# A change to a kernel

A Trainium2 kernel in raw Bass. Each change is traced through the code before it is run; then its result is given, and at the end why.

## The inputs

From the reference program:

~~~python
kernel_name = 'mk_sandwich_d1_jaxref_r2_2c6d74'
_drawn_inputs = setup_inputs
def setup_inputs(seed: int=0):
    np.random.seed(seed)
    _w = jnp.asarray
    def _L0_attn_setup():
        import jax, jax.numpy as jnp
        import numpy as np
        NUM_HEADS = 16
        key = jax.random.key(seed)
        ks = jax.random.split(key, 9)
        B, S, D = (2, 1024, 1024)
        scale = 1.0 / np.sqrt(D).astype(np.float32)
        x = jax.random.normal(ks[0], (B, S, D), jnp.float32)
        wq = jax.random.normal(ks[1], (D, D), jnp.float32) * scale
        wk = jax.random.normal(ks[2], (D, D), jnp.float32) * scale
        wv = jax.random.normal(ks[3], (D, D), jnp.float32) * scale
        wo = jax.random.normal(ks[4], (D, D), jnp.float32) * scale
        bq = jax.random.normal(ks[5], (D,), jnp.float32) * 0.02
        bk = jax.random.normal(ks[6], (D,), jnp.float32) * 0.02
        bv = jax.random.normal(ks[7], (D,), jnp.float32) * 0.02
        bo = jax.random.normal(ks[8], (D,), jnp.float32) * 0.02
        return {'x': x, 'wq': wq, 'bq': bq, 'wk': wk, 'bk': bk, 'wv': wv, 'bv': bv, 'wo': wo, 'bo': bo}
    _L0_attn_in = _L0_attn_setup()
    def _L0_ffn_setup():
        import jax, jax.numpy as jnp
        import numpy as np
        B, T, D = (4, 512, 1024)
        N, S, H = (8, 8, 8)
        ETA = 1.0
        key = jax.random.key(seed)
        ks = jax.random.split(key, 9)
        return {'x': jax.random.normal(ks[0], (B, T, D), jnp.float32), 'select_weight': jax.random.normal(ks[1], (N, D, S), jnp.float32) / D, 'select_mean_diff': jax.random.normal(ks[2], (N, D), jnp.float32) / D, 'imp_center': jax.random.normal(ks[3], (N,), jnp.float32), 'imp_slope': jax.random.normal(ks[4], (N,), jnp.float32) * 5.0, 'lora_update': jax.random.normal(ks[5], (N, D, H), jnp.float32) * 0.02, 'lora_degen': jax.random.normal(ks[6], (N, D, H), jnp.float32) * 0.02, 'bias_w': jax.random.normal(ks[7], (N, D), jnp.float32) * 0.02, 'debias_w': jax.random.normal(ks[8], (N, D), jnp.float32) * 0.02}
    _L0_ffn_in = _L0_ffn_setup()
    _d = {'L0_attn_x': _L0_attn_in['x'], 'L0_attn_wq': _L0_attn_in['wq'], 'L0_attn_bq': _L0_attn_in['bq'], 'L0_attn_wk': _L0_attn_in['wk'], 'L0_attn_bk': _L0_attn_in['bk'], 'L0_attn_wv': _L0_attn_in['wv'], 'L0_attn_bv': _L0_attn_in['bv'], 'L0_attn_wo': _L0_attn_in['wo'], 'L0_attn_bo': _L0_attn_in['bo'], 'L0_ffn_select_weight': _L0_ffn_in['select_weight'], 'L0_ffn_select_mean_diff': _L0_ffn_in['select_mean_diff'], 'L0_ffn_imp_center': _L0_ffn_in['imp_center'], 'L0_ffn_imp_slope': _L0_ffn_in['imp_slope'], 'L0_ffn_lora_update': _L0_ffn_in['lora_update'], 'L0_ffn_lora_degen': _L0_ffn_in['lora_degen'], 'L0_ffn_bias_w': _L0_ffn_in['bias_w'], 'L0_ffn_debias_w': _L0_ffn_in['debias_w']}
    _x0 = _d['L0_attn_x']
    _d['L0_attn_x'] = jax.random.normal(jax.random.fold_in(jax.random.key(seed), 1), (2, 2048, 1024), dtype=_x0.dtype)
    del _x0
    return _d
def setup_inputs(seed=0):
    import zlib
    import numpy as np
    out = dict(_drawn_inputs(seed))
    spreads = {}
    factors = {'L0_attn_bq': 4.513, 'L0_attn_bk': 8.0, 'L0_ffn_debias_w': 5.239}
    for name, (base, spread) in spreads.items():
        noise = np.random.default_rng([zlib.crc32(name.encode()), seed]).standard_normal(out[name].shape)
        drawn = base * np.exp(spread * noise) if base else spread * noise
        out[name] = jnp.asarray(drawn.astype(out[name].dtype))
    for name, factor in factors.items():
        out[name] = (out[name] * factor).astype(out[name].dtype)
    return out
~~~

## The kernel

This version passes the check below. Parts that the changes do not touch are left out, as marked.

~~~python
# ... lines 1 to 3 stand in the diff
ALU = mybir.AluOpType
ACT = mybir.ActivationFunctionType
F32 = mybir.dt.float32
F16 = mybir.dt.float16
BF16 = mybir.dt.bfloat16
AX_X = mybir.AxisListType.X
P = 128
B, S, D, H = 2, 2048, 1024, 16
HD = D // H
BH = B * H
KT = D // P
EPS = 1e-5
TOK = 512
SUB = TOK // P
NC = S // TOK
QT = S // P
# ... lines 20 to 26 stand in the diff
def project_phase(nc, x, w_qkv, b_cols, b_v, ident_in, q_scratch, k_scratch, v_scratch):
    with ExitStack() as ctx:
        sb = lambda name, shape, dt: ctx.enter_context(nc.sbuf_tensor(name, shape, dt))
        psum = lambda name, shape: ctx.enter_context(nc.psum_tensor(name, shape, F32))
        sem = lambda name: ctx.enter_context(nc.semaphore(name))
        NT = B * NC
        N_QK = 2 * D // P
        N_V = SUB * D // 512
        WRING = 3
        ident = sb("ident_a", [P, P], F32)
        bias_cols = sb("bias_cols", [P, N_QK], F32)
        bias_scaled = sb("bias_scaled", [P, N_QK], F32)
        bv_row = sb("bv_row", [P, D], F32)
        w_raw = sb("w_raw", [P, WRING, D], F32)
        w_hi = sb("w_hi", [P, 3, KT, D], F16)
        w_lo = sb("w_lo", [P, 3, KT, D], F16)
# ... lines 43 to 50 left out
        xt_hi = sb("xt_hi", [P, 2, KT, TOK], F16)
        xt_lo = sb("xt_lo", [P, 2, KT, TOK], F16)
        qk_full = sb("qk_full", [P, 4, TOK], F32)
        qk_split = sb("qk_split", [P, 4, 2, TOK], F16)
        v_full = sb("v_full", [P, 2, 512], F32)
        v_split = sb("v_split", [P, 2, H, 2, HD], F16)
        tr_ps = [psum(f"tr_ps{i}", [P, TOK]) for i in range(2)]
        qk_ps = [psum(f"qk_ps{i}", [P, TOK]) for i in range(4)]
        v_ps = [psum(f"v_ps{i}", [P, 512]) for i in range(2)]
        consts_loaded = sem("consts_loaded_a")
        set_done = sem("set_done_a")
# ... lines 62 to 95 left out
        block = ctx.enter_context(nc.Block())
        @block.sync
        def _(sp):
            sp.dma_start(x_in[:], x_view[0, 0]).then_inc(x_loaded, 16)
            sp.dma_start(ident[:], ident_in).then_inc(consts_loaded, 16)
# ... lines 101 to 132 left out
        def _(pool):
            nc.gpsimd.memset(eps[:], EPS).then_inc(set_done, 1)
            nc.gpsimd.memset(minus_half[:], -0.5).then_inc(set_done, 1)
            pool.wait_ge(set_done, 2)
# ... lines 137 to 140 left out
            def norm_scale(n):
                pool.wait_ge(moments_done, n + 1)
                nc.gpsimd.tensor_tensor(var_eps[:], moments[:, :, 1], eps[:], ALU.add).then_inc(var_done, 1)
# ... lines 144 to 152 left out
        def _(dve):
            dve.wait_ge(consts_loaded, 48)
            nc.vector.tensor_scalar(bias_scaled[:], bias_cols[:], QKV_SCALE, None, ALU.mult).then_inc(consts_scaled, 1)
            nc.vector.tensor_scalar(bv_row[:], bv_row[:], QKV_SCALE, None, ALU.mult).then_inc(consts_scaled, 1)
            def norm_stats(n):
                dve.wait_ge(x_loaded, 16 * n + 16)
                for s in range(SUB):
                    for h in range(2):
                        last = nc.vector.bn_stats(stats[:, s, h, :], x_in[:, s, h * 512:(h + 1) * 512])
                last.then_inc(stats_done, 1)
                dve.wait_ge(stats_done, 1)
                dve.sem_clear(stats_done)
                for s in range(SUB):
                    last = nc.vector.bn_aggr(moments[:, s, :], stats[:, s].rearrange("p h e -> p (h e)"))
                last.then_inc(moments_done, 1)
            def norm_apply(n):
# ... lines 169 to 171 left out
                for s in range(SUB):
                    nc.vector.tensor_scalar(x_norm[:, s, :], x_in[:, s, :], moments[:, s, 0:1], rstd[:, s:s + 1],
                                            ALU.subtract, ALU.mult).then_inc(x_norm_done, 1)
            def xt_low(n, b, k):
                dve.wait_ge(xt_hi_done, KT * n + k + 1)
                nc.vector.scalar_tensor_tensor(xt_lo[:, b, k, :], tr_ps[k % 2][:], X_SCALE, xt_hi[:, b, k, :],
                                               ALU.mult, ALU.subtract).then_inc(xt_lo_done, 1)
            def split_weight(m, k):
                n = m * KT + k
                dve.wait_ge(w_hi_done, n + 1)
                nc.vector.scalar_tensor_tensor(w_lo[:, m, k, :], w_raw[:, n % WRING, :], W_SCALE, w_hi[:, m, k, :],
                                               ALU.mult, ALU.subtract).then_inc(w_lo_done, 1)
            def step(n, c, b, first, last):
# ... lines 185 to 191 left out
                for j in range(N_QK):
# ... lines 193 to 195 left out
                    nc.vector.tensor_tensor(qk_split[:, j % 4, 1, :], qk_full[:, j % 4, :], qk_split[:, j % 4, 0, :],
                                            ALU.subtract).then_inc(qk_lo_done, 1)
# ... lines 198 to 204 left out
                def v_low(j):
# ... lines 206 to 208 left out
                    nc.vector.tensor_tensor(v_split[:, s % 2, heads, 1, :],
                                            v_full[:, j % 2, :].rearrange("p (h f) -> p h f", f=HD),
                                            v_split[:, s % 2, heads, 0, :], ALU.subtract).then_inc(v_lo_done, 1)
                for j in range(N_V):
# ... lines 213 to 216 left out
                    nc.vector.scalar_tensor_tensor(v_full[:, j % 2, :], v_ps[j % 2][:], PROJ_UNSCALE,
                                                   bv_row[:, half * 512:(half + 1) * 512],
                                                   ALU.mult, ALU.add).then_inc(v_full_done, 1)
# ... lines 220 to 225 left out
        def _(act):
            act.wait_ge(consts_scaled, 2)
            def xt_high(n, b, k):
                act.wait_ge(tr_done, KT * n + k + 1)
                nc.scalar.activation(xt_hi[:, b, k, :], tr_ps[k % 2][:], ACT.Copy, scale=X_SCALE).then_inc(
                    xt_hi_done, 1)
            def split_weight(m, k):
                n = m * KT + k
                act.wait_ge(w_loaded[n % WRING], 16 * (n // WRING + 1))
                nc.scalar.activation(w_hi[:, m, k, :], w_raw[:, n % WRING, :], ACT.Copy, scale=W_SCALE).then_inc(
                    w_hi_done, 1)
            def step(n, c, b, first, last):
# ... lines 238 to 242 left out
                for j in range(N_QK):
# ... lines 244 to 249 left out
                    nc.scalar.activation(qk_full[:, j % 4, :], qk_ps[j % 4][:], ACT.Identity,
                                         bias=bias_scaled[:, j:j + 1], scale=PROJ_UNSCALE).then_inc(qk_full_done, 1)
                    nc.scalar.activation(qk_split[:, j % 4, 0, :], qk_ps[j % 4][:], ACT.Identity,
                                         bias=bias_scaled[:, j:j + 1], scale=PROJ_UNSCALE).then_inc(qk_hi_done, 1)
                    if not last and j >= KT:
                        xt_high(n + 1, 1 - b, j - KT)
                for j in range(N_V):
# ... lines 257 to 261 left out
                    nc.scalar.activation(v_split[:, s % 2, heads, 0, :],
                                         v_full[:, j % 2, :].rearrange("p (h f) -> p h f", f=HD),
                                         ACT.Copy).then_inc(v_hi_done, 1)
            tiles(act, step)
        @block.tensor
        def _(pe):
            def transposes(n, k):
                if not isinstance(n, int) or n > 0 or k >= 2:
                    pe.wait_ge(xt_lo_done, KT * n + k - 1)
                for s in range(SUB):
                    last = nc.tensor.transpose(tr_ps[k % 2][:, s * P:(s + 1) * P], x_norm[:, s, k * P:(k + 1) * P],
                                               ident[:])
                last.then_inc(tr_done, 1)
            def step(n, c, b, first, last):
                if first:
# ... lines 277 to 281 left out
                for j in range(N_QK):
                    m, cols = j // KT, slice((j % KT) * P, (j % KT + 1) * P)
                    if first and j % KT == 0:
                        pe.wait_ge(w_lo_done, KT * (m + 1))
                    if not first or j >= 4:
                        pe.wait_ge(qk_hi_done, N_QK * n + j - 3)
                    for k in range(KT):
                        nc.tensor.matmul(qk_ps[j % 4][:], w_lo[:, m, k, cols], xt_hi[:, b, k, :], start=(k == 0),
                                         stop=False)
                        nc.tensor.matmul(qk_ps[j % 4][:], w_hi[:, m, k, cols], xt_lo[:, b, k, :], start=False,
                                         stop=False)
                        mm = nc.tensor.matmul(qk_ps[j % 4][:], w_hi[:, m, k, cols], xt_hi[:, b, k, :], start=False,
                                              stop=(k == KT - 1))
                    mm.then_inc(qk_ps_done, 1)
                    if not last and j >= KT:
                        if j == KT:
                            pe.wait_ge(x_norm_done, SUB * n + 2 * SUB)
                        transposes(n + 1, j - KT)
                if first:
                    pe.wait_ge(w_lo_done, 3 * KT)
                for j in range(N_V):
                    toks, cols = slice(j // 2 * P, (j // 2 + 1) * P), slice(j % 2 * 512, (j % 2 + 1) * 512)
                    if not first or j >= 2:
                        pe.wait_ge(v_full_done, N_V * n + j - 1)
                    for k in range(KT):
                        nc.tensor.matmul(v_ps[j % 2][:], xt_lo[:, b, k, toks], w_hi[:, 2, k, cols], start=(k == 0),
                                         stop=False)
                        nc.tensor.matmul(v_ps[j % 2][:], xt_hi[:, b, k, toks], w_lo[:, 2, k, cols], start=False,
                                         stop=False)
                        mm = nc.tensor.matmul(v_ps[j % 2][:], xt_hi[:, b, k, toks], w_hi[:, 2, k, cols], start=False,
# ... lines 312 to 397 stand in the diff
            sp.dma_start(ident[:], ident_in).then_inc(consts_loaded, 16)
# ... lines 399 to 653 stand in the diff
        sb = lambda name, shape, dt: ctx.enter_context(nc.sbuf_tensor(name, shape, dt))
        psum = lambda name, shape: ctx.enter_context(nc.psum_tensor(name, shape, F32))
        sem = lambda name: ctx.enter_context(nc.semaphore(name))
        NT = B * QT
        HALF = 512
        halves = [slice(0, HALF), slice(HALF, D)]
        SEL, LOW, DIF = slice(0, 64), slice(64, 128), slice(128, 136)
        ident = sb("ident_c", [P, P], F32)
        w_raw = sb("wo_raw", [P, 2, D], F32)
        w_hi = sb("wo_hi", [P, KT, D], F16)
        w_lo = sb("wo_lo", [P, KT, D], F16)
        bo_row = sb("bo_row", [P, D], F32)
        ffn_w = sb("ffn_w", [P, KT, FF], F32)
# ... lines 667 to 679 left out
        ot_hi = [sb(f"ot_hi{i}", [P, KT, P], F16) for i in range(2)]
        ot_lo = [sb(f"ot_lo{i}", [P, KT, P], F16) for i in range(2)]
# ... lines 682 to 710 left out
        set_done = sem("set_done_c")
# ... lines 712 to 763 left out
        block = ctx.enter_context(nc.Block())
        @block.sync
        def _(sp):
            def load(m, t, r):
                sp.dma_start(o_in[r][:].rearrange("p (h f) -> p h f", f=HD), o_view[r % 2, t]).then_inc(
                    tile_loaded[r], 16)
                sp.dma_start(x_in[r][:], x_view[r % 2, t]).then_inc(tile_loaded[r], 16)
            sp.dma_start(ident[:], ident_in).then_inc(consts_loaded, 16)
# ... lines 772 to 799 left out
        def _(pe):
            def transpose_attention(m, r):
                for h in range(2):
# ... lines 803 to 805 left out
                    for k in range(4):
                        at = slice((4 * h + k) * P, (4 * h + k + 1) * P)
                        tr = nc.tensor.transpose(ot_ps[h][:, k * P:(k + 1) * P], o_in[r][:, at], ident[:])
                    tr.then_inc(ot_ps_done, 1)
            def project(m, r, h):
# ... lines 811 to 814 left out
                for k in range(KT):
# ... lines 816 to 819 left out
                    mm = nc.tensor.matmul(proj_ps[h][:], ot_hi[r % 2][:, k, :], w_hi[:, k, halves[h]], start=False,
                                          stop=(k == KT - 1))
                mm.then_inc(proj_done, 1)
            def transpose_x2(m, r):
                pe.wait_ge(x2_done, m + 1)
                for h in range(2):
                    if h == 0 and (not isinstance(m, int) or m > 1):
                        pe.wait_ge(mixed_done, 2 * m - 2)
                    for k in range(4):
                        at = slice((4 * h + k) * P, (4 * h + k + 1) * P)
                        tr = nc.tensor.transpose(ffn_ps[h][:, k * P:(k + 1) * P], x2[r][:, at], ident[:])
                    tr.then_inc(x2t_ps_done, 1)
            def ffn_dots(m):
# ... lines 833 to 835 left out
                for k in range(KT):
                    mm = nc.tensor.matmul(dots_ps[:], x2t[:, k, :], ffn_w[:, k, :], start=(k == 0),
# ... lines 838 to 1094 left out
    q_scratch = nc.dram_tensor("q_scratch", (NC, BH, HD, 2, TOK), F16, kind="Internal").ap()
    k_scratch = nc.dram_tensor("k_scratch", (NC, BH, HD, 2, TOK), F16, kind="Internal").ap()
    v_scratch = nc.dram_tensor("v_scratch", (BH, P, QT, 2 * HD), F16, kind="Internal").ap()
# ... lines 1098 to 1101 left out
def kernel(L0_attn_x, L0_attn_wq, L0_attn_bq, L0_attn_wk, L0_attn_bk, L0_attn_wv, L0_attn_bv, L0_attn_wo, L0_attn_bo,
# ... lines 1103 to 1132 left out
    for name, array in arrays.items():
        array = np.ascontiguousarray(array)
        given[f"in_{name}"] = array
        aps.append(nc.dram_tensor(f"in_{name}", array.shape, mybir.dt.from_np(array.dtype), kind="ExternalInput").ap())
    aps.append(nc.dram_tensor("out", (B * S, D), F32, kind="ExternalOutput").ap())
# ... lines 1138 to 1140 left out
~~~

## The check

Each version is built for the chip and then run in the instruction-level simulator with its race detector on. The run must end, and the outputs must be finite and agree with the reference within bounds. A version can fail by a data race, a semaphore race, a deadlock, NaN or inf, wrong values, a read of memory that it has not written, or a refusal by the build. The simulator fills memory that was never written with NaN and refuses most reads of bytes that still belong to an earlier tile.

## Change 1, to the kernel above

~~~diff
--- before.py
+++ after.py
@@ -1,3 +1,4 @@
+import math
 from contextlib import ExitStack
 import concourse.bass as bass
 from concourse import mybir
@@ -20,7 +21,9 @@
 N_EXP, N_SEL, N_LOW = 8, 8, 8
 FF = N_EXP * N_SEL + N_EXP * N_LOW + N_EXP
 MIX = N_EXP * N_LOW + N_EXP
-X_SCALE, W_SCALE, QKV_SCALE, P_SCALE = 2.0 ** 4, 2.0 ** 8, 2.0 ** 3, 2.0 ** 15
+X_SCALE, W_SCALE, QKV_SCALE, P_SCALE = 2.0 ** 4, 2.0 ** 8, 2.0 ** 3, 2.0 ** 8
+LOG_P_SCALE = math.log(P_SCALE)
+MAX_SCALE = 2.0 ** 5
 PROJ_UNSCALE = QKV_SCALE / (X_SCALE * W_SCALE)
 SOFTMAX_SCALE = HD ** -0.5 / QKV_SCALE ** 2
 OUT_UNSCALE = 1.0 / (QKV_SCALE * W_SCALE)
@@ -312,86 +315,89 @@
                                               stop=(k == KT - 1))
                     mm.then_inc(v_ps_done, 1)
             tiles(pe, step)
-UNIT_KEYS = 8
-UNITS = []
-for t in range(QT):
-    cut = t + 1 if t < UNIT_KEYS else (t + 2) // 2
-    UNITS += [(t, k, n) for k, n in ((0, cut), (cut, t + 1 - cut)) if n]
-NU = len(UNITS)
-N_ONE = UNIT_KEYS
-N_TWO = QT - UNIT_KEYS
-GROUPS = []
-for u, (_, _, n) in enumerate(UNITS):
-    cut = n if n <= 4 else (n + 1) // 2
-    GROUPS += [(u, j, m) for j, m in ((0, cut), (cut, n - cut)) if m]
-NG = len(GROUPS)
-PT_SLOT = [2 * (u % 2) + (j > 0) for u, j, _ in GROUPS]
-UNIT_GROUPS = [[g for g in range(NG) if GROUPS[g][0] == u] for u in range(NU)]
+GQ = 4
+N_GROUPS = QT // GQ
+BANK = 512
+BANKS = []
+for g in range(N_GROUPS):
+    for kb in range(GQ * g + 1):
+        BANKS.append([(g, kb, GQ * g, 0)])
+    BANKS.append([(g, GQ * g + 1, GQ * g + 1, 0), (g, GQ * g + 3, GQ * g + 3, 3 * P)])
+    BANKS.append([(g, GQ * g + 2, GQ * g + 2, (1 - len(BANKS) % 2) * 2 * P)])
+NB = len(BANKS)
+NU = NB // 2
+FIRST_BANK = [min(b for b in range(NB) if BANKS[b][0][0] == g) for g in range(N_GROUPS)]
+LAST_BANK = [max(b for b in range(NB) if BANKS[b][0][0] == g) for g in range(N_GROUPS)]
+UNIT_COLS = [(BANKS[2 * u][0][3] if len(BANKS[2 * u]) == 1 else 0,
+              BANK + sum((GQ * g + GQ - t) * P for g, _, t, _ in BANKS[2 * u + 1])) for u in range(NU)]
+CHUNKS = [(t, k, min(GQ, t + 1 - k)) for t in range(QT) for k in range(0, t + 1, GQ)]
+N_CHUNKS = len(CHUNKS)
+CHUNK_SUM = [sum(c[2] for c in CHUNKS[:i + 1]) for i in range(N_CHUNKS)]
+CHUNK_UNIT = [(s - 1) * NU // CHUNK_SUM[-1] for s in CHUNK_SUM]
+LAST_CHUNK = [max(i for i in range(N_CHUNKS) if CHUNKS[i][0] // GQ == g) for g in range(N_GROUPS)]
+ROW_UNIT = [CHUNK_UNIT[i] + 1 for i in LAST_CHUNK]
+assert ROW_UNIT[-1] == NU and max(ROW_UNIT[:-1]) < NU
 HEAD_LOADS = 7
-MERGE = {"top": 2, "shrink": 4, "invert": 7, "scale": 9, "add": 16}
+SLOTS = 3
 def attend_phase(nc, q_scratch, k_scratch, v_scratch, o_scratch, ident_in, mask_in):
     with ExitStack() as ctx:
         sb = lambda name, shape, dt: ctx.enter_context(nc.sbuf_tensor(name, shape, dt))
         psum = lambda name, shape: ctx.enter_context(nc.psum_tensor(name, shape, F32))
         sem = lambda name: ctx.enter_context(nc.semaphore(name))
+        slots = range(SLOTS)
         ident = sb("ident_b", [P, P], F32)
-        ident16 = sb("ident16", [P, P], BF16)
+        ident_bf = sb("ident_bf", [P, P], BF16)
+        ident_f16 = sb("ident_f16", [P, P], F16)
         mask = sb("mask", [P, P], BF16)
-        q_hi2 = [sb(f"q_hi2_{i}", [P, S], F16) for i in range(2)]
-        q_lo2 = [sb(f"q_lo2_{i}", [P, S], F16) for i in range(2)]
-        k_both = [sb(f"k_both_{i}", [P, S], F16) for i in range(2)]
-        v_both = [sb(f"v_both_{i}", [P, QT, 2, HD], F16) for i in range(2)]
-        probs = [sb(f"probs{i}", [P, UNIT_KEYS * P], F32) for i in range(3)]
-        pt_hi = sb("pt_hi", [P, 4, 4 * P], F16)
-        pt_lo = sb("pt_lo", [P, 4, 4 * P], F16)
-        row_max = [sb(f"row_max{i}", [P, NU], F32) for i in range(2)]
-        neg_max = [sb(f"neg_max{i}", [P, NU], F32) for i in range(2)]
-        row_sum = [sb(f"row_sum{i}", [P, NU], F32) for i in range(2)]
-        o_unit = [sb(f"o_unit{i}", [P, NU, HD], F32) for i in range(2)]
-        o_head = [sb(f"o_head{i}", [P, QT, HD], F32) for i in range(2)]
-        neg_scale = sb("neg_scale", [P, 1], F32)
-        neg_top = sb("neg_top", [P, N_TWO], F32)
-        gap = sb("gap", [P, N_TWO, 2], F32)
-        shrink = sb("shrink", [P, N_TWO, 2], F32)
-        sum_part = sb("sum_part", [P, N_TWO, 2], F32)
-        sum_all = sb("sum_all", [P, QT], F32)
-        inv_sum = sb("inv_sum", [P, QT], F32)
-        weight = sb("weight", [P, NU], F32)
-        s_ps = [psum(f"s_ps{i}", [P, UNIT_KEYS * P]) for i in range(2)]
-        t_ps = [psum(f"t_ps{i}", [P, 4 * P]) for i in range(3)]
-        o_ps = psum("o_ps", [P, HD])
+        exp_bias = sb("exp_bias", [P, 1], F32)
+        q_hi2 = [sb(f"q_hi2_{i}", [P, S], F16) for i in slots]
+        k_both = [sb(f"k_both_{i}", [P, S], F16) for i in slots]
+        q_lo_max = [sb(f"q_lo_max_{i}", [P, S], F16) for i in slots]
+        k_hi_one = [sb(f"k_hi_one_{i}", [P, S], F16) for i in slots]
+        v_one = [sb(f"v_one_{i}", [P, QT, 2, HD + 2], F16) for i in slots]
+        probs = [sb(f"probs{i}", [P, 2 * BANK], F32) for i in range(3)]
+        p_hi = [sb(f"p_hi{i}", [P, 2 * BANK], F16) for i in range(3)]
+        p_lo = [sb(f"p_lo{i}", [P, 2 * BANK], F16) for i in range(3)]
+        chunk_max = sb("chunk_max", [P, N_GROUPS, GQ, N_GROUPS], F32)
+        group_max = sb("group_max", [P, N_GROUPS, GQ], F32)
+        max_cols = sb("max_cols", [P, GQ, HD + 1], F16)
+        zeros = sb("zeros", [P, BANK], F16)
+        inv_sum = sb("inv_sum", [P, GQ], F32)
+        o_head = [sb(f"o_head{i}", [P, QT, HD], F32) for i in slots]
+        st_ps = [psum(f"st_ps{i}", [P, 2 * BANK]) for i in range(2)]
+        max_ps = [psum(f"max_ps{i}", [P, BANK]) for i in range(2)]
+        row_ps = psum("row_ps", [P, BANK])
+        o_ps = psum("o_ps", [P, GQ, P])
         consts_loaded = sem("consts_loaded_b")
-        head_loaded = [sem(f"head_loaded{i}") for i in range(2)]
-        ident16_done = sem("ident16_done")
+        head_loaded = [sem(f"head_loaded{i}") for i in slots]
+        zero_done = sem("zero_done")
         set_done = sem("set_done_b")
-        s_done = sem("s_done")
-        max_done = sem("max_done")
-        neg_done = sem("neg_done")
+        chunk_ps_done = sem("chunk_ps_done")
+        chunk_done = sem("chunk_done")
+        group_max_done = sem("group_max_done")
+        max_cols_done = sem("max_cols_done")
+        row_ps_done = sem("row_ps_done")
+        row_done = sem("row_done")
+        st_done = sem("st_done")
         exp_done = sem("exp_done")
-        t_done = sem("t_done")
-        pt_hi_done = sem("pt_hi_done")
-        pt_lo_done = sem("pt_lo_done")
+        hi0_done = sem("hi0_done")
+        lo0_done = sem("lo0_done")
+        hi1_done = sem("hi1_done")
+        lo1_done = sem("lo1_done")
         pv_done = sem("pv_done")
-        o_unit_done = sem("o_unit_done")
-        top_done = sem("top_done")
-        gap_done = sem("gap_done")
-        shrink_done = sem("shrink_done")
-        part_done = sem("part_done")
-        sum_done = sem("sum_done")
         inv_done = sem("inv_done")
-        weight_done = sem("weight_done")
-        scaled_done = sem("scaled_done")
-        merged_done = sem("merged_done")
-        o_stored = [sem(f"o_stored{i}") for i in range(2)]
+        o_done = sem("o_done")
+        o_stored = [sem(f"o_stored{i}") for i in slots]
         def heads(eng, head):
             head(0, 0, 0, True, False)
-            with eng.Fori(0, BH // 2 - 1) as i:
-                head(2 * i + 1, 1, i, False, False)
-                head(2 * i + 2, 0, i + 1, False, False)
-            head(BH - 1, 1, BH // 2 - 1, False, True)
-        def t_bank(g):
-            u, j, _ = GROUPS[g]
-            return t_ps[2] if j else t_ps[u % 2]
+            with eng.Fori(0, (BH - 2) // SLOTS) as i:
+                head(3 * i + 1, 1, i, False, False)
+                head(3 * i + 2, 2, i, False, False)
+                head(3 * i + 3, 0, i + 1, False, False)
+            head(BH - 1, 1, BH // SLOTS, False, True)
+        def chunks(u):
+            return [i for i in range(N_CHUNKS) if CHUNK_UNIT[i] == u]
+        SETS = 4 * SLOTS + 5
         block = ctx.enter_context(nc.Block())
         @block.sync
         def _(sp):
@@ -399,255 +405,233 @@
             sp.dma_start(mask[:], mask_in).then_inc(consts_loaded, 16)
             def load(n, slot):
                 halves = (slice(0, HD), slice(HD, P))
-                for part, tile in ((0, q_hi2), (1, q_lo2)):
-                    for rows in halves:
-                        sp.dma_start(tile[slot][rows, :].rearrange("f (c n) -> f c n", c=NC),
-                                     q_scratch[:, n, :, part, :].rearrange("c f n -> f c n")).then_inc(
-                            head_loaded[slot], 16)
+                by_feature = lambda tile, rows: tile[slot][rows, :].rearrange("f (c n) -> f c n", c=NC)
+                q_part = lambda part: q_scratch[:, n, :, part, :].rearrange("c f n -> f c n")
+                k_part = lambda part: k_scratch[:, n, :, part, :].rearrange("c f n -> f c n")
                 for part, rows in enumerate(halves):
-                    sp.dma_start(k_both[slot][rows, :].rearrange("f (c n) -> f c n", c=NC),
-                                 k_scratch[:, n, :, part, :].rearrange("c f n -> f c n")).then_inc(
-                        head_loaded[slot], 16)
-                sp.dma_start(v_both[slot][:].rearrange("p t l f -> p (t l f)"),
-                             v_scratch[n].rearrange("p t e -> p (t e)")).then_inc(head_loaded[slot], 16)
+                    sp.dma_start(by_feature(q_hi2, rows), q_part(0)).then_inc(head_loaded[slot], 16)
+                    sp.dma_start(by_feature(k_both, rows), k_part(part)).then_inc(head_loaded[slot], 16)
+                sp.dma_start(by_feature(q_lo_max, halves[0]), q_part(1)).then_inc(head_loaded[slot], 16)
+                sp.dma_start(by_feature(k_hi_one, halves[0]), k_part(0)).then_inc(head_loaded[slot], 16)
+                sp.dma_start(v_one[slot][:, :, :, 0:HD], v_scratch[n].rearrange("p t (l f) -> p t l f", l=2)).then_inc(
+                    head_loaded[slot], 16)
             def store(n, slot):
-                sp.wait_ge(merged_done, 2 * n + 2)
+                sp.wait_ge(o_done, N_GROUPS * n + N_GROUPS)
                 sp.dma_start(o_scratch[n], o_head[slot][:].rearrange("p t f -> p (t f)")).then_inc(o_stored[slot], 16)
-            load(0, 0)
-            load(1, 1)
-            with sp.Fori(0, BH // 2 - 1) as i:
-                for slot in range(2):
-                    n = 2 * i + 2 + slot
-                    sp.wait_ge(pv_done, NU * n - NU)
-                    load(n, slot)
-                    store(n - 2, slot)
-            store(BH - 2, 0)
-            store(BH - 1, 1)
-            for slot in range(2):
-                sp.wait_ge(o_stored[slot], 16 * (BH // 2 + 1))
+            for n in range(SLOTS):
+                load(n, n)
+            store(0, 0)
+            load(SLOTS, 0)
+            with sp.Fori(0, (BH - 2) // SLOTS - 1) as i:
+                for r in range(SLOTS):
+                    store(3 * i + 1 + r, (1 + r) % SLOTS)
+                    load(3 * i + 1 + r + SLOTS, (1 + r) % SLOTS)
+            for n in range(BH - 4, BH):
+                store(n, n % SLOTS)
+                if n + SLOTS < BH:
+                    load(n + SLOTS, n % SLOTS)
+            for slot in slots:
+                sp.wait_ge(o_stored[slot], 16 * (len(range(slot, BH, SLOTS)) + 1))
         @block.tensor
         def _(pe):
-            def scores(u, n, slot, use):
-                t, k0, blocks = UNITS[u]
-                if u == 0:
+            def chunk_scores(i, n, slot, use):
+                t, k0, blocks = CHUNKS[i]
+                if i == 0:
                     pe.wait_ge(head_loaded[slot], 16 * HEAD_LOADS * use + 16 * HEAD_LOADS)
-                for j in range(0, blocks, 4):
-                    w = min(4, blocks - j) * P
-                    keys = slice((k0 + j) * P, (k0 + j) * P + w)
-                    dst = s_ps[u % 2][:, j * P:j * P + w]
-                    diagonal = k0 + j + w // P == t + 1
-                    nc.tensor.matmul(dst, q_lo2[slot][:, t * P:(t + 1) * P], k_both[slot][:, keys], start=True,
-                                     stop=False)
-                    mm = nc.tensor.matmul(dst, q_hi2[slot][:, t * P:(t + 1) * P], k_both[slot][:, keys], start=False,
-                                          stop=not diagonal)
-                    if diagonal:
-                        mm = nc.tensor.matmul(dst[:, w - P:w], ident16[:], mask[:], start=False, stop=True)
-                mm.then_inc(s_done, 1)
-            def transposes(g, n):
-                u, j, blocks = GROUPS[g]
-                if j == 0:
-                    pe.wait_ge(exp_done, NU * n + u + 1)
-                before = [x for x in range(NG) if t_bank(x) is t_bank(g)]
-                back = max([x for x in before if x < g], default=before[-1] - NG)
-                if not isinstance(n, int) or NG * n + back >= 0:
-                    pe.wait_ge(pt_lo_done, NG * n + back + 1)
-                for i in range(blocks):
-                    tr = nc.tensor.transpose(t_bank(g)[:, i * P:(i + 1) * P],
-                                             probs[u % 3][:, (j + i) * P:(j + i + 1) * P], ident[:])
-                tr.then_inc(t_done, 1)
-            def times_v(u, n, slot):
-                t, k0, blocks = UNITS[u]
-                if not isinstance(n, int) or NU * n + u > 0:
-                    pe.wait_ge(o_unit_done, NU * n + u)
-                for g in UNIT_GROUPS[u]:
-                    _, j, count = GROUPS[g]
-                    pe.wait_ge(pt_lo_done, NG * n + g + 1)
-                    for i in range(count):
-                        at = slice(i * P, (i + 1) * P)
-                        kb = k0 + j + i
-                        nc.tensor.matmul(o_ps[:], pt_lo[:, PT_SLOT[g], at], v_both[slot][:, kb, 0, :], start=(j + i == 0),
-                                         stop=False)
-                        nc.tensor.matmul(o_ps[:], pt_hi[:, PT_SLOT[g], at], v_both[slot][:, kb, 1, :], start=False,
-                                         stop=False)
-                        mm = nc.tensor.matmul(o_ps[:], pt_hi[:, PT_SLOT[g], at], v_both[slot][:, kb, 0, :], start=False,
-                                              stop=(j + i == blocks - 1))
+                if not isinstance(n, int) or N_CHUNKS * n + i >= 2:
+                    pe.wait_ge(chunk_done, N_CHUNKS * n + i - 1)
+                w = blocks * P
+                diagonal = k0 + blocks == t + 1
+                mm = nc.tensor.matmul(max_ps[i % 2][:, 0:w], q_hi2[slot][:, t * P:(t + 1) * P],
+                                      k_both[slot][:, k0 * P:k0 * P + w], start=True, stop=not diagonal)
+                if diagonal:
+                    mm = nc.tensor.matmul(max_ps[i % 2][:, w - P:w], ident_bf[:], mask[:], start=False, stop=True)
+                mm.then_inc(chunk_ps_done, 1)
+            def max_row(g, n):
+                pe.wait_ge(max_cols_done, N_GROUPS * n + g + 1)
+                if not isinstance(n, int) or N_GROUPS * n + g > 0:
+                    pe.wait_ge(row_done, N_GROUPS * n + g)
+                for b in range(GQ):
+                    mm = nc.tensor.matmul(row_ps[0:HD + 1, b * P:(b + 1) * P], max_cols[:, b, :], ident_f16[:],
+                                          start=True, stop=True)
+                mm.then_inc(row_ps_done, 1)
+            def scores(u, n, slot):
+                if not isinstance(n, int) or NU * n + u >= 2:
+                    pe.wait_ge(exp_done, NU * n + u - 1)
+                for b in (2 * u, 2 * u + 1):
+                    if b in FIRST_BANK:
+                        pe.wait_ge(row_done, N_GROUPS * n + BANKS[b][0][0] + 1)
+                    for g, kb, t, at in BANKS[b]:
+                        w = (GQ * g + GQ - t) * P
+                        at += b % 2 * BANK
+                        keys, queries = slice(kb * P, (kb + 1) * P), slice(t * P, t * P + w)
+                        dst = st_ps[u % 2][:, at:at + w]
+                        nc.tensor.matmul(dst, k_hi_one[slot][:, keys], q_lo_max[slot][:, queries], start=True, stop=False)
+                        mm = nc.tensor.matmul(dst, k_both[slot][:, keys], q_hi2[slot][:, queries], start=False,
+                                              stop=(kb != t))
+                        if kb == t:
+                            mm = nc.tensor.matmul(dst[:, 0:P], mask[:], ident_bf[:], start=False, stop=True)
+                mm.then_inc(st_done, 1)
+            def times_v(b, n, slot):
+                u = b // 2
+                pe.wait_ge((lo0_done, lo1_done)[b % 2], NU * n + u + 1)
+                first = b in FIRST_BANK
+                if first and (not isinstance(n, int) or N_GROUPS * n + BANKS[b][0][0] > 0):
+                    pe.wait_ge(o_done, N_GROUPS * n + BANKS[b][0][0])
+                if first:
+                    nc.tensor.matmul(o_ps[:], zeros[:, 0:P], zeros[:], start=True, stop=False)
+                for g, kb, t0, at in BANKS[b]:
+                    at += b % 2 * BANK
+                    for t in range(t0, GQ * g + GQ):
+                        rows = slice(at + (t - t0) * P, at + (t - t0 + 1) * P)
+                        dst = o_ps[:, t % GQ, 0:HD + 1]
+                        nc.tensor.matmul(dst, p_lo[u % 3][:, rows], v_one[slot][:, kb, 0, 0:HD + 1], start=False, stop=False)
+                        nc.tensor.matmul(dst, p_hi[u % 3][:, rows], v_one[slot][:, kb, 1, 0:HD + 1], start=False, stop=False)
+                        mm = nc.tensor.matmul(dst, p_hi[u % 3][:, rows], v_one[slot][:, kb, 0, 0:HD + 1], start=False,
+                                              stop=(b == LAST_BANK[g] and t == GQ * g + GQ - 1))
                 mm.then_inc(pv_done, 1)
             def head(n, slot, use, first, last):
-                if first:
-                    scores(0, n, slot, use)
-                    scores(1, n, slot, use)
+                after, before = (slot + 1) % SLOTS, (slot + 2) % SLOTS
                 for u in range(NU):
-                    transposes(UNIT_GROUPS[u][0], n)
-                    if u + 2 < NU:
-                        scores(u + 2, n, slot, use)
-                    elif not last:
-                        scores(u + 2 - NU, n + 1, 1 - slot, use + slot)
-                    for g in UNIT_GROUPS[u][1:]:
-                        transposes(g, n)
-                    if u >= 1:
-                        times_v(u - 1, n, slot)
+                    scores(u, n, slot)
+                    if u >= 2:
+                        times_v(2 * u - 4, n, slot)
                     elif not first:
-                        times_v(NU - 1, n - 1, 1 - slot)
+                        times_v(2 * u - 4 + NB, n - 1, before)
+                    if u == 0:
+                        max_row(N_GROUPS - 1, n)
+                    if not last:
+                        for g in range(N_GROUPS):
+                            if ROW_UNIT[g] == u:
+                                max_row(g, n + 1)
+                        for i in chunks(u):
+                            chunk_scores(i, n + 1, after, use + (slot == SLOTS - 1))
+                    if u >= 2:
+                        times_v(2 * u - 3, n, slot)
+                    elif not first:
+                        times_v(2 * u - 3 + NB, n - 1, before)
                 if last:
-                    times_v(NU - 1, n, slot)
+                    for b in range(NB - 4, NB):
+                        times_v(b, n, slot)
             pe.wait_ge(consts_loaded, 32)
-            pe.wait_ge(ident16_done, 1)
+            pe.wait_ge(set_done, SETS)
+            for i in range(N_CHUNKS):
+                chunk_scores(i, 0, 0, 0)
+                for g in range(N_GROUPS - 1):
+                    if i == LAST_CHUNK[g] + 1:
+                        max_row(g, 0)
             heads(pe, head)
         @block.vector
         def _(dve):
+            for i in slots:
+                nc.vector.memset(q_lo_max[i][HD:P, :], 0.0).then_inc(set_done, 1)
+                nc.vector.memset(k_hi_one[i][HD:P, :], 0.0).then_inc(zero_done, 1)
+                nc.vector.memset(v_one[i][:, :, 0, HD:HD + 1], 1.0).then_inc(set_done, 1)
+                nc.vector.memset(v_one[i][:, :, 1, HD:HD + 1], 0.0).then_inc(set_done, 1)
+            dve.wait_ge(zero_done, SLOTS)
+            for i in slots:
+                nc.vector.memset(k_hi_one[i][HD:HD + 1, :], MAX_SCALE).then_inc(set_done, 1)
+            nc.vector.memset(max_cols[:], 0.0).then_inc(set_done, 1)
+            nc.vector.memset(zeros[:], 0.0).then_inc(set_done, 1)
+            nc.vector.memset(exp_bias[:], LOG_P_SCALE).then_inc(set_done, 1)
             dve.wait_ge(consts_loaded, 32)
-            nc.vector.tensor_copy(ident16[:], ident[:]).then_inc(ident16_done, 1)
-            def maximum(u, n, slot):
-                dve.wait_ge(s_done, NU * n + u + 1)
-                nc.vector.tensor_reduce(row_max[slot][:, u:u + 1], s_ps[u % 2][:, 0:UNITS[u][2] * P], AX_X,
-                                        ALU.max).then_inc(max_done, 1)
-            def low_part(g, n):
-                dve.wait_ge(pt_hi_done, NG * n + g + 1)
-                w = GROUPS[g][2] * P
-                nc.vector.scalar_tensor_tensor(pt_lo[:, PT_SLOT[g], 0:w], t_bank(g)[:, 0:w], P_SCALE, pt_hi[:, PT_SLOT[g], 0:w],
-                                               ALU.mult, ALU.subtract).then_inc(pt_lo_done, 1)
-            def merge_top(n, slot):
-                dve.wait_ge(neg_done, NU * n + NU)
-                nm = neg_max[slot][:, N_ONE:NU].rearrange("p (t h) -> p t h", h=2)
-                nc.vector.tensor_tensor(neg_top[:], nm[:, :, 0], nm[:, :, 1], ALU.min).then_inc(top_done, 1)
-            def invert(n):
-                dve.wait_ge(sum_done, 2 * n + 2)
-                nc.vector.reciprocal(inv_sum[:], sum_all[:]).then_inc(inv_done, 1)
+            nc.vector.tensor_copy(ident_bf[:], ident[:]).then_inc(set_done, 1)
+            nc.vector.tensor_copy(ident_f16[:], ident[:]).then_inc(set_done, 1)
+            dve.wait_ge(set_done, SETS)
+            def maxima(i, n):
+                t, k0, blocks = CHUNKS[i]
+                dve.wait_ge(chunk_ps_done, N_CHUNKS * n + i + 1)
+                nc.vector.tensor_reduce(chunk_max[:, t // GQ, t % GQ, k0 // GQ:k0 // GQ + 1], max_ps[i % 2][:, 0:blocks * P],
+                                        AX_X, ALU.max).then_inc(chunk_done, 1)
+                g = t // GQ
+                if i == LAST_CHUNK[g]:
+                    dve.wait_ge(chunk_done, N_CHUNKS * n + i + 1)
+                    nc.vector.tensor_reduce(group_max[:, g, :], chunk_max[:, g, :, 0:g + 1], AX_X, ALU.max).then_inc(
+                        group_max_done, 1)
+                    dve.wait_ge(group_max_done, N_GROUPS * n + g + 1)
+                    if not isinstance(n, int) or N_GROUPS * n + g > 0:
+                        dve.wait_ge(row_ps_done, N_GROUPS * n + g)
+                    nc.vector.tensor_scalar(max_cols[:, :, HD], group_max[:, g, :], -1.0 / MAX_SCALE, None,
+                                            ALU.mult).then_inc(max_cols_done, 1)
+            def split_bank1(u, n):
+                cols = slice(BANK, UNIT_COLS[u][1])
+                dve.wait_ge(exp_done, NU * n + u + 1)
+                if not isinstance(n, int) or NU * n + u >= 3:
+                    dve.wait_ge(pv_done, NB * n + 2 * u - 4)
+                nc.vector.tensor_copy(p_hi[u % 3][:, cols], probs[u % 3][:, cols]).then_inc(hi1_done, 1)
+                dve.wait_ge(hi1_done, NU * n + u + 1)
+                nc.vector.tensor_tensor(p_lo[u % 3][:, cols], probs[u % 3][:, cols], p_hi[u % 3][:, cols],
+                                        ALU.subtract).then_inc(lo1_done, 1)
+            def output(g, n, slot, use):
+                dve.wait_ge(pv_done, NB * n + LAST_BANK[g] + 1)
+                nc.vector.reciprocal(inv_sum[:], o_ps[:, :, HD]).then_inc(inv_done, 1)
+                dve.wait_ge(inv_done, N_GROUPS * n + g + 1)
+                if g == 0:
+                    dve.wait_ge(o_stored[slot], 16 * use + 16)
+                nc.vector.tensor_tensor(o_head[slot][:, GQ * g:GQ * g + GQ, :], o_ps[:, :, 0:HD],
+                                        inv_sum[:].unsqueeze(2).broadcast_to([P, GQ, HD]), ALU.mult).then_inc(o_done, 1)
             def head(n, slot, use, first, last):
-                if first:
-                    maximum(0, n, slot)
-                    maximum(1, n, slot)
                 for u in range(NU):
-                    low_part(UNIT_GROUPS[u][0], n)
-                    if u + 2 < NU:
-                        maximum(u + 2, n, slot)
-                    elif not last:
-                        maximum(u + 2 - NU, n + 1, 1 - slot)
-                    for g in UNIT_GROUPS[u][1:]:
-                        low_part(g, n)
-                    if u == MERGE["top"] and not first:
-                        merge_top(n - 1, 1 - slot)
-                    if u == MERGE["invert"] and not first:
-                        invert(n - 1)
+                    if not last:
+                        for i in chunks(u):
+                            maxima(i, n + 1)
+                    split_bank1(u, n)
+                    for g in range(N_GROUPS):
+                        if LAST_BANK[g] // 2 + 2 == u:
+                            output(g, n, slot, use)
+                        if LAST_BANK[g] // 2 + 2 == u + NU and not first:
+                            output(g, n - 1, (slot + 2) % SLOTS, use - (slot == 0))
                 if last:
-                    merge_top(n, slot)
-                    invert(n)
+                    output(N_GROUPS - 1, n, slot, use)
+            for i in range(N_CHUNKS):
+                maxima(i, 0)
             heads(dve, head)
         @block.scalar
         def _(act):
-            def exponentials(u, n, slot):
-                act.wait_ge(neg_done, NU * n + u + 1)
-                if u == 0 and (not isinstance(n, int) or n >= 2):
-                    act.wait_ge(merged_done, 2 * n - 2)
-                w = UNITS[u][2] * P
-                nc.scalar.activation(probs[u % 3][:, 0:w], s_ps[u % 2][:, 0:w], ACT.Exp, bias=neg_max[slot][:, u:u + 1],
-                                     scale=SOFTMAX_SCALE, accum_out=row_sum[slot][:, u:u + 1]).then_inc(exp_done, 1)
-            def high_part(g, n):
-                act.wait_ge(t_done, NG * n + g + 1)
-                w = GROUPS[g][2] * P
-                nc.scalar.activation(pt_hi[:, PT_SLOT[g], 0:w], t_bank(g)[:, 0:w], ACT.Copy, scale=P_SCALE).then_inc(
-                    pt_hi_done, 1)
-            def output(u, n, slot):
-                act.wait_ge(pv_done, NU * n + u + 1)
-                nc.scalar.activation(o_unit[slot][:, u, :], o_ps[:], ACT.Copy, scale=1.0 / P_SCALE).then_inc(
-                    o_unit_done, 1)
-            def shrink_factors(n):
-                act.wait_ge(gap_done, n + 1)
-                nc.scalar.activation(shrink[:], gap[:], ACT.Exp).then_inc(shrink_done, 1)
+            act.wait_ge(set_done, SETS)
+            def max_row(g, n, slot):
+                act.wait_ge(row_ps_done, N_GROUPS * n + g + 1)
+                nc.scalar.activation(q_lo_max[slot][HD:HD + 1, g * BANK:(g + 1) * BANK], row_ps[HD:HD + 1, :],
+                                     ACT.Copy).then_inc(row_done, 1)
+            def exponentials(u, n):
+                act.wait_ge(st_done, NU * n + u + 1)
+                if not isinstance(n, int) or NU * n + u >= 3:
+                    act.wait_ge(lo0_done, NU * n + u - 2)
+                    act.wait_ge(lo1_done, NU * n + u - 2)
+                cols = slice(*UNIT_COLS[u])
+                nc.scalar.activation(probs[u % 3][:, cols], st_ps[u % 2][:, cols], ACT.Exp, bias=exp_bias[:],
+                                     scale=SOFTMAX_SCALE).then_inc(exp_done, 1)
+            def high_bank0(u, n):
+                act.wait_ge(exp_done, NU * n + u + 1)
+                if not isinstance(n, int) or NU * n + u >= 3:
+                    act.wait_ge(pv_done, NB * n + 2 * u - 4)
+                cols = slice(UNIT_COLS[u][0], BANK)
+                nc.scalar.activation(p_hi[u % 3][:, cols], probs[u % 3][:, cols], ACT.Copy).then_inc(hi0_done, 1)
             def head(n, slot, use, first, last):
-                if first:
-                    exponentials(0, n, slot)
                 for u in range(NU):
-                    if u >= 2:
-                        output(u - 2, n, slot)
-                    elif not first:
-                        output(NU - 2 + u, n - 1, 1 - slot)
-                    high_part(UNIT_GROUPS[u][0], n)
-                    if u + 1 < NU:
-                        exponentials(u + 1, n, slot)
-                    elif not last:
-                        exponentials(0, n + 1, 1 - slot)
-                    for g in UNIT_GROUPS[u][1:]:
-                        high_part(g, n)
-                    if u == MERGE["shrink"] and not first:
-                        shrink_factors(n - 1)
-                if last:
-                    output(NU - 2, n, slot)
-                    output(NU - 1, n, slot)
-                    shrink_factors(n)
+                    exponentials(u, n)
+                    high_bank0(u, n)
+                    if u == 0:
+                        max_row(N_GROUPS - 1, n, slot)
+                    if not last:
+                        for g in range(N_GROUPS):
+                            if ROW_UNIT[g] == u:
+                                max_row(g, n + 1, (slot + 1) % SLOTS)
+            for g in range(N_GROUPS - 1):
+                max_row(g, 0, 0)
             heads(act, head)
         @block.gpsimd
         def _(pool):
-            nc.gpsimd.memset(neg_scale[:], -SOFTMAX_SCALE).then_inc(set_done, 1)
-            pool.wait_ge(set_done, 1)
-            for slot in range(2):
+            for slot in slots:
                 pool.sem_inc(o_stored[slot], 16)
-            def negate(u, n, slot):
-                pool.wait_ge(max_done, NU * n + u + 1)
-                nc.gpsimd.tensor_tensor(neg_max[slot][:, u:u + 1], row_max[slot][:, u:u + 1], neg_scale[:],
-                                        ALU.mult).then_inc(neg_done, 1)
-            pairs = lambda x: x[:, N_ONE:NU].rearrange("p (t h) -> p t h", h=2)
-            def merge_gap(n, slot):
-                pool.wait_ge(top_done, n + 1)
-                nc.gpsimd.tensor_tensor(gap[:], neg_top[:].unsqueeze(2).broadcast_to([P, N_TWO, 2]),
-                                        pairs(neg_max[slot]), ALU.subtract).then_inc(gap_done, 1)
-            def merge_part(n, slot):
-                pool.wait_ge(shrink_done, n + 1)
-                nc.gpsimd.tensor_tensor(sum_part[:], shrink[:], pairs(row_sum[slot]), ALU.mult).then_inc(part_done, 1)
-            def merge_sum(n, slot):
-                pool.wait_ge(part_done, n + 1)
-                nc.gpsimd.tensor_tensor(sum_all[:, N_ONE:QT], sum_part[:, :, 0], sum_part[:, :, 1],
-                                        ALU.add).then_inc(sum_done, 1)
-                nc.gpsimd.tensor_copy(sum_all[:, 0:N_ONE], row_sum[slot][:, 0:N_ONE]).then_inc(sum_done, 1)
-            def merge_weight(n, slot):
-                pool.wait_ge(inv_done, n + 1)
-                nc.gpsimd.tensor_tensor(pairs(weight), shrink[:],
-                                        inv_sum[:, N_ONE:QT].unsqueeze(2).broadcast_to([P, N_TWO, 2]),
-                                        ALU.mult).then_inc(weight_done, 1)
-                nc.gpsimd.tensor_copy(weight[:, 0:N_ONE], inv_sum[:, 0:N_ONE]).then_inc(weight_done, 1)
-            def merge_scale(n, slot, use, piece):
-                at = slice(4 * piece, 4 * piece + 4)
-                if piece == 0:
-                    pool.wait_ge(weight_done, 2 * n + 2)
-                    pool.wait_ge(o_unit_done, NU * n + NU)
-                    pool.wait_ge(o_stored[slot], 16 * use + 16)
-                out = o_head[slot][:, at, :] if 4 * piece < N_ONE else o_unit[slot][:, at, :]
-                nc.gpsimd.tensor_tensor(out, o_unit[slot][:, at, :], weight[:, at].unsqueeze(2).broadcast_to([P, 4, HD]),
-                                        ALU.mult).then_inc(scaled_done, 1)
-            def merge_add(n, slot, piece):
-                if piece == 0:
-                    pool.wait_ge(scaled_done, NU // 4 * n + NU // 4)
-                both = o_unit[slot][:, N_ONE + 8 * piece:N_ONE + 8 * piece + 8, :].rearrange(
-                    "p (t h) f -> p t h f", h=2)
-                nc.gpsimd.tensor_tensor(o_head[slot][:, N_ONE + 4 * piece:N_ONE + 4 * piece + 4, :], both[:, :, 0],
-                                        both[:, :, 1], ALU.add).then_inc(merged_done, 1)
-            def merge_step(u, n, slot, use):
-                if u == MERGE["top"] + 1:
-                    merge_gap(n, slot)
-                if u == MERGE["shrink"] + 1:
-                    merge_part(n, slot)
-                if u == MERGE["shrink"] + 2:
-                    merge_sum(n, slot)
-                if u == MERGE["invert"] + 1:
-                    merge_weight(n, slot)
-                if 0 <= u - MERGE["scale"] < NU // 4:
-                    merge_scale(n, slot, use, u - MERGE["scale"])
-                if 0 <= u - MERGE["add"] < 2:
-                    merge_add(n, slot, u - MERGE["add"])
+            def low_bank0(u, n):
+                pool.wait_ge(hi0_done, NU * n + u + 1)
+                cols = slice(UNIT_COLS[u][0], BANK)
+                nc.gpsimd.tensor_tensor(p_lo[u % 3][:, cols], probs[u % 3][:, cols], p_hi[u % 3][:, cols],
+                                        ALU.subtract).then_inc(lo0_done, 1)
             def head(n, slot, use, first, last):
-                if first:
-                    negate(0, n, slot)
-                    negate(1, n, slot)
                 for u in range(NU):
-                    if u + 2 < NU:
-                        negate(u + 2, n, slot)
-                    elif not last:
-                        negate(u + 2 - NU, n + 1, 1 - slot)
-                    if not first:
-                        merge_step(u, n - 1, 1 - slot, use - 1 + slot)
-                if last:
-                    for u in range(NU):
-                        merge_step(u, n, slot, use)
+                    low_bank0(u, n)
             heads(pool, head)
 def finish_phase(nc, x, o_scratch, wo, b_o, ident_in, ffn_in, ffn_probe, ffn_mix, own_in, rank_in, center, slope, out):
     with ExitStack() as ctx:
~~~

### Trace

1. Hunks.
- Hunk 1: imports `math`.
- Hunk 2: `P_SCALE` becomes 2^8; adds `LOG_P_SCALE` and `MAX_SCALE` = 32.
- Hunk 3: new tables (`BANKS`, `UNIT_COLS`, `CHUNKS`, `ROW_UNIT`), `SLOTS` = 3, new SBUF tensors, PSUM `st_ps` (2×2 banks), `max_ps` (2), `row_ps`, `o_ps`, new semaphores, `heads` over three slots, `SETS` = 17.
- Hunk 4: new sync load/store order; PE `chunk_scores`, `max_row`, `scores`, `times_v`; DVE memsets, `maxima`, `split_bank1`, `output`; ACT `max_row`, `exponentials`, `high_bank0`; Pool `low_bank0`.

2. Tables. Group g has 4g+3 banks: 3, 7, 11, 15. So NB = 36, NU = 18, FIRST_BANK = [0, 3, 10, 21], LAST_BANK = [2, 9, 20, 35]. Bank 2 is even, so `at` = 256 and `UNIT_COLS[1]` = (256, 1024). Bank 9 is odd, so `at` = 0, width 256 and `UNIT_COLS[4]` = (0, 768). Each range matches the written columns. N_CHUNKS = 40, total weight 136, LAST_CHUNK = [3, 11, 23, 39], with sums 10, 36, 78, 136. CHUNK_UNIT gives 9·18//136 = 1, 35·18//136 = 4, 77·18//136 = 10, 135·18//136 = 17. ROW_UNIT = [2, 5, 11, 18], and the assert holds.

3. Space and counts. PSUM: 4+2+1+1 = 8 banks. SBUF per partition: 49152 (q/k) + 12672 (`v_one`) + 24576 (probs and splits) + 12288 (`o_head`) plus small tensors, about 100 KiB, far from the limit. `set_done`: 3×3 + 3 + 3 + 2 = 17 = SETS. Loads per head: 4+1+1+1 = 7 = HEAD_LOADS. The memsets of `v_one` column 64 and of rows 64:128 touch bytes that the DMAs (columns 0:64, rows 0:64) do not.

4. Sync order. The loop runs 9 trips: stores 1..27, loads 4..30. The tail stores 28..31 and loads 31. Is `load(n+3)` safe without the removed `pv_done` wait? It follows `store(n)`, which waits `o_done` ≥ 4n+4. That output waited on `pv_done` for bank 35 of head n, the last PE read of the slot. The wait chain covers it. Final waits: slot 0 has 11 stores plus the seed, 16·12, as coded. The last head has use = 32//3 = 10 in slot 1, matching heads 1, 4, …, 31.

5. Deadlock? `load(n+3)` needs output(3, n), which DVE issues at u = 1 of head n+1 (35//2+2 = 19 = 1+18). It is first needed by `chunk_scores` in head n+2. In the prologue, PE `max_row(g,0)` follows chunk LAST+1; DVE's `max_cols` write for g waits `row_ps_done` ≥ g, which PE supplied earlier. `max_row(3,n)` comes at PE u = 0; ACT copies it after exp(0), and `scores` needs it at u = 10. In `times_v`, bank 3 is issued at u = 3 after bank 2 and waits `o_done` ≥ 4n+1. DVE issues output(0) at u = 3 after `maxima` and `split_bank1(3)`. The latter needs exp(3) and `pv_done` ≥ 36n+2, both from PE work placed before bank 3. Bank 21 at u = 12 has the same shape. No cycle appears.

6. PSUM reuse. `scores(u)` waits `exp_done` ≥ u−1, the reader of unit u−2. `chunk_scores(i)` waits `chunk_done` ≥ i−1. PE `max_row` waits `row_done` for the previous copy. A first bank waits `o_done`. In bank 1 the second entry's `start=True` clears the bank's bits after the first entry's group has stopped, and its columns 384:512 are disjoint from 0:384. Four `start=True, stop=True` matmuls share `row_ps` with no accumulation. The zero matmul writes all 512 columns of `o_ps` and sets the bits, so later matmuls add onto zero.

7. `probs`, `p_hi`, `p_lo` ring of 3. exp(u) waits `lo0_done` and `lo1_done` ≥ u−2 (unit u−3); each low part followed its high copy through a wait. Writers of `p_hi[u%3]` wait `pv_done` ≥ 2u−4, banks 0..2u−5, which includes both banks of unit u−3. Pool's write of `p_lo` inherits this through `hi0_done`. Pool touches SBUF only.

8. Same-engine hazards on DVE. `inv_sum` rewrite against the previous multiply: the reciprocal waits `pv_done` of group g, whose first bank waited `o_done`, so the order is closed through PE. `chunk_max[:, g]` rewrite for head n+1 against the earlier group reduce: DVE itself waited `group_max_done` after that reduce. `group_max[:, g]` rewrite against the earlier `tensor_scalar` read: DVE later waited `row_ps_done` for that group, which follows `max_cols_done`. `chunk_max[:, g, :, 0:g+1]`: tiles 4g..4g+3 have g+1 chunks each, so all entries are written. `max_cols` columns 0:64 come from the memset.

9. `q_lo_max` row 64. ACT writes it for head n+1 in slot n+1; the last reader was head n−2's `scores`, ordered by `st_done` waits since. The startup memset is ordered by `act.wait_ge(set_done, SETS)`. The copy reads `row_ps[64:65]`, within the 65 partitions written, and starts at partition 64 on both sides.

10. Arithmetic. Row 64 contributes 32·(−max/32). The other terms are k_hi·q_lo + (k_hi+k_lo)·q_hi. Raw scores carry a factor 64, with standard deviation near 512, so max/32 is near 60 and fits fp16. Its rounding shifts the raw score by about 1, or 0.002 after `SOFTMAX_SCALE` = 1/512, and cancels in the normalisation. Probabilities stay near 256 at most. Column 64 sums p_lo + p_hi, and the ratio cancels `P_SCALE`; the output keeps the factor 8 as before. Small p_lo values go subnormal, an error near 6e-8 against a sum of at least 256. The mask as `lhsT` yields mask transposed, [key, query], which suits transposed scores. The mask's values are left out.

11. Legality. Each matmul output stays within one bank and 512 columns. The zero matmul has a [P, 4, 128] output against a [P, 512] moving operand: equal counts, contiguous. Exp reads two banks in one instruction, which the Trainium skill (Advanced Engine Details and Errata) says trn2 allows. The output multiply has one PSUM input. `stop=True` is set only on tile 4g+3, while the other tiles' regions are read without a stop of their own; the Trainium skill (PSUM — Partial Sum Buffer) states that on hardware the last flag has no effect and that hardware allows a synchronised mid-group read. The `v_one` DMA moves 128-byte runs, 4096 in all, far below the descriptor limit. bf16 and fp16 matmuls share a group, each with matching operand types.

12. Semaphore waits. `set_done` is awaited only at its full 17, `zero_done` at 3. `head_loaded[slot]` is awaited at whole multiples of 112, and the next load into that slot follows that wait through the `o_done` chain. `o_stored` 16·use+16 is awaited before the next store of the slot can issue. All other semaphores have a single producing engine.

13. Weighing. No step reached a fault. The riskiest access is the zero matmul overwriting `o_ps` while DVE may still read the previous group; `pe.wait_ge(o_done, N_GROUPS * n + BANKS[b][0][0])` closes it. Remaining risk lies in checks on the `o_ps` shape and stop flags. The forecast is a pass.

Verdict before the run: it passes the check (chance of passing: 66 in 100).

### Result

The version passed the check.

## Why change 1 passed

A near version failed with a data race:

~~~text
RaceCondition: Single-core race (core 0)
WRITE(v_one_0) without proper synchronization with prior op WRITE(v_one_0) which is DVE instruction #477, but this WRITE is only synchronized with DVE instructions through #474. The current op is SDMA packets on HWDGE queue of SP (qSPDynamicHW) engines 0,1,2,3,4,5,6,7,8,9,10,11,12,13,14,15 (#203 on engine 0).
The two writes touch different bytes of one aligned 4-byte SBUF block, which the hardware read-modify-writes as a unit.
Prior Instruction I-8628 : DVE Memset out=[dt.float16@v_one_0_set+64:[[2080, 128], [130, 16]]] mode=Const constant=15360  update:S[set_done_b]++1
[cut]
~~~

From that version to this one (the hunks that bear on the fault; 4 others are left out):

~~~diff
--- before.py
+++ after.py
@@ -355,5 +355,5 @@
         q_lo_max = [sb(f"q_lo_max_{i}", [P, S], F16) for i in slots]
         k_hi_one = [sb(f"k_hi_one_{i}", [P, S], F16) for i in slots]
-        v_one = [sb(f"v_one_{i}", [P, QT, 2, HD + 1], F16) for i in slots]
+        v_one = [sb(f"v_one_{i}", [P, QT, 2, HD + 2], F16) for i in slots]
         probs = [sb(f"probs{i}", [P, 2 * BANK], F32) for i in range(3)]
         p_hi = [sb(f"p_hi{i}", [P, 2 * BANK], F16) for i in range(3)]
@@ -483,9 +486,8 @@
                         rows = slice(at + (t - t0) * P, at + (t - t0 + 1) * P)
                         dst = o_ps[:, t % GQ, 0:HD + 1]
-                        nc.tensor.matmul(dst, p_lo[u % 3][:, rows], v_one[slot][:, kb, 0, :], start=first, stop=False)
-                        first = False
-                        nc.tensor.matmul(dst, p_hi[u % 3][:, rows], v_one[slot][:, kb, 1, :], start=False, stop=False)
-                        mm = nc.tensor.matmul(dst, p_hi[u % 3][:, rows], v_one[slot][:, kb, 0, :], start=False,
-                                              stop=(b == LAST_BANK[g] or kb == t))
+                        nc.tensor.matmul(dst, p_lo[u % 3][:, rows], v_one[slot][:, kb, 0, 0:HD + 1], start=False, stop=False)
+                        nc.tensor.matmul(dst, p_hi[u % 3][:, rows], v_one[slot][:, kb, 1, 0:HD + 1], start=False, stop=False)
+                        mm = nc.tensor.matmul(dst, p_hi[u % 3][:, rows], v_one[slot][:, kb, 0, 0:HD + 1], start=False,
+                                              stop=(b == LAST_BANK[g] and t == GQ * g + GQ - 1))
                 mm.then_inc(pv_done, 1)
             def head(n, slot, use, first, last):
~~~

The tightest place is `v_one`: at start-up the sync queue loads columns `0:HD` while VectorE memsets column `HD`, and no semaphore joins them (`load(n, n)` has no wait on `set_done`). The rule comes from the message: two unordered writes, one by an engine and one by a DMA, race when they touch "different bytes of one aligned 4-byte SBUF block". The alignment rule of the Trainium skill (SBUF — State Buffer) asks for a start at a multiple of the element size.

In the near version rows were `HD + 1` = 65 fp16 elements, 130 bytes. The memset printed as `+64:[[2080, 128], [130, 16]]`, constant 15360 (fp16 1.0), writes element 64 of the first part, bytes 128–129. The second part begins at element 65, bytes 130–131, which the DMA writes. Both lie in the block 128–131.

This version declares `[P, QT, 2, HD + 2]`: each row is 66 elements, 132 bytes = 33 words. Every row starts on a word, the DMA fills bytes 0–127, and the memset's block 128–131 holds only column 64 and the unwritten column 65. The matmuls read `0:HD + 1`, so the padding column stays unread. The memsets of rows `HD:P` lie on other partitions than the loads. Behaviour on the chip: not run.

The trace in hindsight. Step 3 closed the deciding pair, DMA against memset on `v_one`, on the wrong ground: "touch bytes that the DMAs … do not". True, but the near version's bytes were also disjoint and it raced; the `HD + 2` padding (132-byte rows) protects, and no step named it. Step 13 ranked another access riskiest.

Step 3's counts hold, the 49152 bytes for q/k (12×4096) included; step 11's 4096 runs (128×16×2) holds. Step 11's "the other tiles' regions are read without a stop" follows the code.

Step 10 rested on left-out mask values. The pass settles step 13's doubts on the `o_ps` shape and stop flags for builder and simulator only.

To carry over. When an engine memset and a DMA fill neighbouring columns of one 2-byte SBUF tensor with no wait between them, compute byte offsets for every row and check that no aligned 4-byte block holds bytes from both; an odd row length puts a row's last column and the next row's first in one block at every second row boundary.
